# A change to a kernel

A Trainium2 kernel in raw Bass. Each change is traced through the code before it is run; then its result is given, and at the end why.

## The inputs

From the reference program:

~~~python
kernel_name = 'mk_decoder_postln_d1_seqx_r4_18b121'
~~~

The reference program's inputs, by name, type and shape:

~~~text
x: float32 [8, 112, 256]
ctx_1024: float32 [8, 375, 256]
mask_Bx1x1xS2_ff0: float32 [8, 1, 1, 375]
L0_attn_W1: float32 [256, 256]
L0_attn_b1: float32 [256]
L0_attn_W2: float32 [256, 256]
L0_attn_b2: float32 [256]
L0_attn_W3: float32 [256, 256]
L0_attn_b3: float32 [256]
L0_attn_W4: float32 [256, 256]
L0_attn_b4: float32 [256]
L0_xattn_cq_w: float32 [256, 256]
L0_xattn_cq_b: float32 [256]
L0_xattn_ck_w: float32 [256, 256]
L0_xattn_ck_b: float32 [256]
L0_xattn_cv_w: float32 [256, 256]
L0_xattn_cv_b: float32 [256]
L0_xattn_co_w: float32 [256, 256]
L0_xattn_co_b: float32 [256]
L0_xattn_co_g: float32 [256]
L0_xattn_co_be: float32 [256]
L0_xattn_sq_w: float32 [256, 256]
L0_xattn_sq_b: float32 [256]
L0_xattn_sk_w: float32 [256, 256]
L0_xattn_sk_b: float32 [256]
L0_xattn_sv_w: float32 [256, 256]
L0_xattn_sv_b: float32 [256]
L0_xattn_so_w: float32 [256, 256]
L0_xattn_so_b: float32 [256]
L0_xattn_so_g: float32 [256]
L0_xattn_so_be: float32 [256]
L0_xattn_fi_w: float32 [256, 1024]
L0_xattn_fi_b: float32 [1024]
L0_xattn_fo_w: float32 [1024, 256]
L0_xattn_fo_b: float32 [256]
L0_xattn_fo_g: float32 [256]
L0_xattn_fo_be: float32 [256]
L0_ffn_centroids: float32 [8, 256]
L0_ffn_gamma: float32 [8, 256]
L0_ffn_beta: float32 [8, 256]
L0_ffn_W1: float32 [8, 1024, 256]
L0_ffn_b1: float32 [8, 1024]
L0_ffn_W2: float32 [8, 256, 1024]
L0_ffn_b2: float32 [8, 256]
~~~

## The kernel

This version passes the check below. Parts that the changes do not touch are left out, as marked.

~~~python
import numpy as np
import concourse.bass as bass
from concourse import mybir
from contextlib import ExitStack, nullcontext
F32 = mybir.dt.float32
I32 = mybir.dt.int32
U32 = mybir.dt.uint32
ALU = mybir.AluOpType
ACT = mybir.ActivationFunctionType
AX = mybir.AxisListType
B, S, D, KX = 8, 112, 256, 375
H, HD = 16, 16
F, E = 1024, 8
C = D // 128
FC = F // 128
FEED = [((0, 1), 34), ((2, 3), 39), ((4, 5), 45), ((6,), 48), ((7,), 52)]
FN = max(len(batches) for batches, _ in FEED) * S
KP, KC = 125, 3
HG = 4
NG = H // HG
GROUPS = B * NG
HB = 128 // HD
VW = D + HD
EXTRA = (B * S - 1) // 128
TILES = E + EXTRA
XW = D + 4
ALPHA, TOKEN, MEAN, RSTD = range(D, XW)
NR = 6
RS, RP, RO = 4, 2, 2
EPS = 1e-5
FAR = 4096.0
COLS = dict(b1=0, b2=2, b3=4, cqb=6, ckb=8, cvb=10, sqb=12, skb=14, svb=16, fib=18, cog=26, cobe=28,
            sog=30, sobe=32, gamma=34, beta=50, moeb1=66, cent=130)
NCOLS = 146
ROWS = ["b4", "cob", "cog", "cobe", "sob", "sog", "sobe", "fob", "fog", "fobe"]
WEIGHTS = ["W1", "W2", "W3", "W4", "cq", "ck", "cv", "co", "sq", "sk", "sv", "so"]
def steps():
    ticks = {}
    def at(t, stage, i, rank):
        ticks.setdefault(t, []).append((rank, stage, i))
    for u in range(B):
        a = u if u < 4 else 4 * u - 9
        for rank, (stage, lag) in enumerate((("aqk", -9), ("av", -9), ("as", -8), ("at", -7), ("apv", -6), ("ay", -5),
                                             ("ab", -4), ("ax", -3))):
            at(a + lag, stage, u, 10 + rank)
        c = NG * u
        at(-4 if u == 0 else c - 2, "ckv", u, 30)
        for rank, (stage, i, lag) in enumerate((("cq", u, -2), ("cqb", C * u, -1), ("cqb", C * u + 1, 0),
                                                ("cob", u, 6), ("cot", u, 7), ("cy", u, 8), ("cb", u, 9), ("cx", u, 10),
                                                ("sqk", u, 11), ("sv", u, 11), ("sqb", C * u, 12), ("sqb", C * u + 1, 13),
                                                ("sob", u, 19), ("sot", u, 20), ("sy", u, 21), ("sb", u, 22), ("sx", u, 23))):
            at(c + lag, stage, i, 31 + rank)
        for g in range(NG):
            n = c + g
            for rank, (stage, lag) in enumerate((("cs", 0), ("ct", 1), ("ss", 13), ("cpv", 2), ("st", 14), ("spv", 15))):
                at(n + lag, stage, n, rank)
    for q, (batches, start) in enumerate(FEED):
        for f in range(FC):
            at(start, "f1", q * FC + f, 60 + f)
        for j, u in enumerate(batches):
            for rank, (stage, lag) in enumerate((("f2", 1), ("zf", 2), ("zb", 3), ("zn", 4), ("zx", 4), ("sc", 5), ("rk", 6))):
                at(start + lag + j, stage, u, 70 + rank)
    return [(stage, i) for t in sorted(ticks) for _, stage, i in sorted(ticks[t])]
STEPS = steps()
PLACE = {stage: n for n, stage in enumerate(STEPS)}
def number(increments):
    count, before = 0, {}
    for stage in STEPS:
        if stage[0] in increments:
            before[stage] = count
            count += increments[stage[0]]
    return before, count
OUT, N_OUT = number(dict(aqk=2 * C, av=1, apv=1, ay=1, ax=1, ckv=C + KC, cq=C, cpv=1, cob=1, cot=1, cy=1, cx=1,
                         sqk=2 * C, sv=1, spv=1, sob=1, sot=1, sy=1, sx=1, f2=1, zx=1, sc=1, rk=1))
SCORE, N_SCORE = number({"as": 1, "cs": HG, "ss": 1, "f1": 1})
PT, N_PT = number({"at": 1, "ct": KC, "st": 1})
OPENED, N_NORM = number(dict(ay=1, cy=1, sy=1, f2=1, zf=1))
FINISHED, _ = number(dict(ab=1, cb=1, sb=1, zf=1, zb=1))
FINISHES = dict(ay="ab", cy="cb", sy="sb", f2="zf", zf="zb")
PROBS, _ = number({"as": 1, "cs": HG, "ss": HG})
MASKED, _ = number({"cs": HG})
NEGMAX, _ = number({"as": 1, "ss": 1})
NORMED, _ = number({"at": 1})
SPREAD, _ = number({"cqb": 1, "sqb": 1})
RESID, _ = number(dict(ab=1, cb=1, sb=1))
HIDDEN, _ = number({"f1": 1})
KEPT, _ = number({"cq": 1})
def decoder_layer(nc, xT, xrow, ctxT, mask, weights, fi, fo, cols, rows, b2rows, moe, x_slots, x_more, out):
    ctx = ExitStack()
    with ctx:
        def sb(name, shape, dt=F32):
            return ctx.enter_context(nc.sbuf_tensor(name, shape, dt))
        def sem(name):
            return ctx.enter_context(nc.semaphore(name))
        MOE_WORDS = E * 2 * C * F
        ARENA = 48834
        arena = sb("arena", [128, ARENA])
        top = [0]
        def take(words):
            top[0] += words
            assert top[0] <= ARENA, top
            return arena[:, top[0] - words:top[0]]
        def ring(words, shape, n=2):
            names, sizes = shape
            return take(n * words).rearrange(f"p (r {' '.join(names)}) -> p r {' '.join(names)}", r=n, **dict(zip(names, sizes)))
        rows_T = (("c", "s"), (C, S))
        wA = take(4 * C * D).rearrange("p (w c n) -> p w c n", w=4, c=C)
        xT_sb = take(B * C * S).rearrange("p (b c s) -> p b c s", b=B, c=C)
        QTa, KTa, OTa = ring(C * S, rows_T), ring(C * S, rows_T), ring(C * S, rows_T)
        va = take(4 * D).rearrange("p (u v) -> p u v", u=4)
        probsA = take(2 * S).rearrange("p (r s) -> p r s", r=2)
        probsTA = take(2 * S).rearrange("p (r s) -> p r s", r=2)
        first_end = top[0]
        wC = take(4 * C * D).rearrange("p (w c n) -> p w c n", w=4, c=C)
        x1T = ring(C * S, rows_T, 4)
        QTc, OTc = ring(C * S, rows_T, 1), ring(C * S, rows_T, 1)
        keysT = take(2 * C * KX).rearrange("p (r c k) -> p r c k", r=2, c=C)
        context = take(2 * C * KX).rearrange("p (r c k) -> p r c k", r=2, c=C)
        values = take(2 * KC * VW).rearrange("p (r k v) -> p r k v", r=2, k=KC)
        masks = take(2 * KX).rearrange("p (r k) -> p r k", r=2)
        qheadsC = take(C * HB * S).rearrange("p (c h s) -> p c h s", c=C, h=HB)
        probsC = take(2 * HG * KX).rearrange("p (r k) -> p r k", r=2 * HG)
        probsTC = take(2 * KC * HG * S).rearrange("p (r k n) -> p r k n", r=2, k=KC)
        headsTC = take(2 * NG * S).rearrange("p (r g s) -> p r g s", r=2, g=NG)
        headsC = take(D)
        cross_end = top[0]
        wS = take(4 * C * D).rearrange("p (w c n) -> p w c n", w=4, c=C)
        x2T = ring(C * S, rows_T)
        QTs, KTs, OTs = ring(C * S, rows_T, 1), ring(C * S, rows_T), ring(C * S, rows_T, 1)
        vrows = take(2 * VW).rearrange("p (u v) -> p u v", u=2)
        qheadsS = take(C * HB * S).rearrange("p (c h s) -> p c h s", c=C, h=HB)
        probsS = take(2 * HG * S).rearrange("p (r k) -> p r k", r=2 * HG)
        probsTS = take(2 * HG * S).rearrange("p (r k n) -> p r k n", r=2, k=1)
        headsTS = take(2 * NG * S).rearrange("p (r g s) -> p r g s", r=2, g=NG)
        headsS = take(D)
        take(max(0, MOE_WORDS - top[0]))
        self_end = top[0]
        fi_sb = take(C * F).rearrange("p (c f) -> p c f", c=C)
        resid = take(B * D).rearrange("p (u d) -> p u d", u=B)
        ybuf = take(NR * D).rearrange("p (r d) -> p r d", r=NR)
        x3T = take(C * B * S).rearrange("p (c n) -> p c n", c=C)
        x5T = ring(C * S, rows_T)
        hiddenT = take(2 * FC * FN).rearrange("p (r f n) -> p r f n", r=2, f=FC)
        zero = arena[:, top[0] - XW:top[0]]
        fo_sb = take(FC * D).rearrange("p (f d) -> p f d", f=FC)
        spread = take(len(ROWS) * D).rearrange("p (r d) -> p r d", r=len(ROWS))
        R = {name: spread[0:S, i] for i, name in enumerate(ROWS)}
        W = {name: (wA, wC, wS)[i // 4][:, i % 4] for i, name in enumerate(WEIGHTS)}
        moe_w = arena[:, 0:MOE_WORDS].rearrange("p (e w) -> p e w", e=E)
        words = MOE_WORDS // E
        assert first_end >= words and cross_end >= 5 * words and self_end >= MOE_WORDS and E * D <= C * F, (first_end, cross_end, self_end)
        late = [MOE_WORDS]
        def take_late(words):
            late[0] += words
            assert late[0] <= ARENA
            return arena[:, late[0] - words:late[0]]
        b2_sb = take_late(E * D).rearrange("p (e d) -> p e d", e=E)
        xs = take_late(4 * XW).rearrange("p (r d) -> p r d", r=4)
        xsn = take_late(2 * D).rearrange("p (r d) -> p r d", r=2)
        xsT = take_late(2 * C * 128).rearrange("p (r c s) -> p r c s", r=2, c=C)
        hid = take_late(F).rearrange("p (h f) -> p h f", h=2)
        hidT = take_late(2 * F).rearrange("p (r f s) -> p r f s", r=2, f=FC)
        yrow = take_late(2 * D).rearrange("p (r d) -> p r d", r=2)
        ys = take_late(2 * D).rearrange("p (r d) -> p r d", r=2)
        xrows = sb("xrows", [128, B, XW])
        x1 = xrows[:, :, 0:D]
        consts = sb("consts", [128, NCOLS])
        ident = sb("ident", [128, 128])
        qmask = sb("qmask", [128, HB])
        negmax = {k: sb("negmax" + k, [128, B, h]) for k, h in (("a", 1), ("c", H), ("s", H))}
        sums = {k: sb("sums" + k, [128, B, h]) for k, h in (("a", 1), ("c", H), ("s", H))}
        recips = {k: sb("recips" + k, [128, B, h]) for k, h in (("a", 1), ("c", H), ("s", H))}
        stats = sb("stats", [128, NR, 6])
        stats5 = sb("stats5", [128, 6])
        meanvar = sb("meanvar", [128, NR, 2])
        vareps = sb("vareps", [128, NR, 1])
        rstd = sb("rstd", [128, NR, 1])
        scal = sb("scal", [128, 3])
        lower = sb("lower", [S, S])
        ones = sb("ones", [S, 128])
        rev = sb("rev", [128, E])
        token = sb("token", [128, B])
        first = sb("first", [128, B])
        best = sb("best", [128, B])
        ex = sb("ex", [128, B])
        marked = sb("marked", [128, E])
        onehot = sb("onehot", [128, B, E])
        chosen = sb("chosen", [128, B, E])
        ranked_for = sb("ranked_for", [128, E])
        rank = sb("rank", [128, B])
        ebase = sb("ebase", [128, B])
        spare = sb("spare", [128, 2, B])
        past = sb("past", [128, B])
        slotf = sb("slotf", [128, B])
        token_slot = sb("token_slot", [128, B], U32)
        token_slot2 = sb("token_slot2", [128, B], U32)
        thr = sb("thr", [128, E, EXTRA])
        over = sb("over", [128, E, EXTRA])
        nmore = sb("nmore", [128, E])
        ends = sb("ends", [128, E])
        base = sb("base", [128, E])
        rt = sb("rt", [128, B, E])
        tidx = sb("tidx", [128, EXTRA, E - 1])
        tge = sb("tge", [128, EXTRA, E - 1])
        tilef = sb("tilef", [128, EXTRA])
        tile_expert = sb("tile_expert", [128, EXTRA + 1], I32)
        tile_token = sb("tile_token", [128, TILES], U32)
        bank = [ctx.enter_context(nc.psum_tensor(f"bank{i}", [128, 512], F32)) for i in range(8)]
        score_bank, pt_bank, out_bank = bank[0:RS], bank[RS:RS + RP], bank[RS + RP:]
        def col(name, i=0, p=128):
            return consts[0:p, COLS[name] + i:COLS[name] + i + 1]
        w_first, w_second, w_cross, w_self, w_ffn = sem("w_first"), sem("w_second"), sem("w_cross"), sem("w_self"), sem("w_ffn")
        consts_in, rows_in, x_early_in, x_late_in, xrow_in, zero_in, moe_b2_in = [sem(n) for n in (
            "consts_in", "rows_in", "x_early_in", "x_late_in", "xrow_in", "zero_in", "moe_b2_in")]
        ctx_in, mask_in = (sem("ctx_in0"), sem("ctx_in1")), (sem("mask_in0"), sem("mask_in1"))
        setup, setup_dve, pool_setup, biases_added = sem("setup"), sem("setup_dve"), sem("pool_setup"), sem("biases_added")
        (out_full, out_free, score_full, pt_full, pt_free, scores_masked, negmax_ready, probs_ready, probs_normed,
         qheads_ready, stats_ready, vareps_ready, rstd_ready, norm_done, resid_ready, x1_biased, hidden_ready,
         dve_chain, pool_chain) = [sem(n) for n in (
            "out_full out_free score_full pt_full pt_free scores_masked negmax_ready probs_ready probs_normed "
            "qheads_ready stats_ready vareps_ready rstd_ready norm_done resid_ready x1_biased hidden_ready "
            "dve_chain pool_chain").split()]
        (e_chain, x5_stats, x5_vareps, x5_rstd, best_ready, exped, alphaed, picked, placed, scattered, totals, more_placed,
         more_scattered, moe_in0, t_normed, t_xT_full, t_xT_ready, t_rows_full, t_rows_copied, t_hid_full, t_hid_ready,
         t_y_full, t_y_added, t_stats, t_rstd, t_y_ready, y_sent) = [sem(n) for n in (
            "e_chain x5_stats x5_vareps x5_rstd best_ready exped alphaed picked placed scattered totals more_placed "
            "more_scattered moe_in0 t_normed t_xT_full t_xT_ready t_rows_full t_rows_copied t_hid_full t_hid_ready "
            "t_y_full t_y_added t_stats t_rstd t_y_ready y_sent").split()]
# ... lines 229 to 236 left out
        def group(n):
            u, g = divmod(n, NG)
            return u, g, g * HG // HB, (g * HG) % HB
        def further_tiles(engine, experts=True):
            engine.wait_ge(more_placed, 3)
            loaded = [engine.value_load(tile_expert[0:1, c:c + 1], min_val=0, max_val=E - 1)
                      for c in (*range(EXTRA if experts else 0), EXTRA)]
            return loaded[-1], loaded[:-1]
        def when_used(engine, used, j):
            return engine.If(used > j - E) if j >= E else nullcontext()
# ... lines 247 to 286 left out
        def _(pe):
            mm = nc.tensor.matmul
            def out_slot(n):
                if n >= RO:
                    pe.wait_ge(out_free, n - RO + 1)
                return out_bank[n % RO]
            def score_slot(n):
                if n >= RS:
                    pe.wait_ge(*score_release[n - RS])
                return score_bank[n % RS]
            def pt_slot(n):
                if n >= RP:
                    pe.wait_ge(pt_free, n - RP + 1)
                return pt_bank[n % RP]
            def project_T(slot, w, m, src, n=S):
                dst = out_slot(slot)
                for k in range(C):
                    last = mm(dst[:, 0:n], w[:, k, m * 128:(m + 1) * 128], src[:, k], start=k == 0, stop=k == C - 1)
                last.then_inc(out_full, 1)
            def project_rows(slot, src, w, rows=S):
                dst = out_slot(slot)
                for k in range(C):
                    last = mm(dst[0:rows, 0:D], src[:, k], w[:, k], start=k == 0, stop=k == C - 1)
                last.then_inc(out_full, 1)
            def transposed_rows(slot, src):
                dst = out_slot(slot)
                for m in range(C):
                    last = nc.tensor.transpose(dst[:, m * S:(m + 1) * S], src[:, m * 128:(m + 1) * 128], ident[0:S, 0:S])
                last.then_inc(out_full, 1)
# ... lines 316 to 483 left out
                        if j < E:
                            for f in range(FC):
                                for c in range(C):
                                    last = mm(bank[2 * (j % 2) + f // 4][:, f % 4 * 128:(f % 4 + 1) * 128],
                                              w1[:, c, f * 128:(f + 1) * 128], xsT[:, j % 2, c], start=c == 0, stop=c == C - 1)
                                if f % 4 == 3:
                                    last.then_inc(t_hid_full, 1)
                        else:
                            for half in range(2):
                                for c in range(C):
                                    last = mm(bank[2 * (j % 2) + half][:, :], xsT[:, j % 2, c], w1[:, c, half * 512:(half + 1) * 512],
                                              start=c == 0, stop=c == C - 1)
                                last.then_inc(t_rows_full, 1)
                j = t - 1
                if 0 <= j < TILES:
                    with when_used(pe, used, j):
                        pe.wait_ge(t_hid_ready, 2 * (j + 1))
                        if j == 1:
                            pe.wait_ge(more_placed, 1)
                        if j >= 2:
                            pe.wait_ge(t_y_added, j - 1)
                        w2 = moe_w[:, bass.ds(expert[j], 1), C * F:].rearrange("p e (f d) -> p (e f) d", f=FC)
                        for f in range(FC):
                            last = mm(bank[6 + j % 2][:, 0:D], hidT[:, j % 2, f], w2[:, f], start=f == 0, stop=f == FC - 1)
                        last.then_inc(t_y_full, 1)
                j = t
                if E <= j < TILES:
                    with when_used(pe, used, j):
                        for half in range(2):
                            pe.wait_ge(t_rows_copied, 2 * (j - E) + half + 1)
                            for f in range(4):
                                last = nc.tensor.transpose(bank[2 * (j % 2) + half][:, f * 128:(f + 1) * 128],
                                                           hid[:, half, f * 128:(f + 1) * 128], ident[:, :])
                            last.then_inc(t_hid_full, 1)
        @block.vector
        def _(dve):
            v = nc.vector
            chain = [0]
            def link(ins):
                chain[0] += 1
                ins.then_inc(dve_chain, 1)
            def linked():
                dve.wait_ge(dve_chain, chain[0])
            dve.wait_ge(setup, 1)
            v.reduce_sum(qmask[:, :], ident[:, :].rearrange("p (h d) -> p h d", d=HD), axis=AX.X).then_inc(setup_dve, 1)
            dve.wait_ge(setup_dve, 1)
            v.tensor_scalar(qmask[:, :], qmask[:, :], 1.0 / HD ** 0.5, None, ALU.mult).then_inc(setup_dve, 1)
            dve.wait_ge(setup, 6)
            dve.wait_ge(consts_in, 16)
            def full(n):
                dve.wait_ge(out_full, n + 1)
                return out_bank[n % RO]
            def open_norm(stage, i):
                k = OPENED[stage, i]
                if k >= NR:
                    was, wi = next(s for s, n in OPENED.items() if n == k - NR)
                    dve.wait_ge(norm_done, FINISHED[FINISHES[was], wi] + 1)
                    if was in ("cy", "sy"):
                        dve.wait_ge(out_full, OUT[was[0] + "x", wi] + 1)
                        dve.wait_ge(resid_ready, B + RESID[was[0] + "b", wi] + 1)
                return k
            def take_stats(k):
                v.bn_stats(stats[0:S, k % NR], ybuf[0:S, k % NR]).then_inc(dve_chain, 1)
                chain[0] += 1
                linked()
                v.bn_aggr(meanvar[0:S, k % NR], stats[0:S, k % NR]).then_inc(stats_ready, 1)
            for stage, i in STEPS:
                kind, slot = stage[0], OUT.get((stage, i))
                if stage in ("aqk", "sqk"):
                    q, kk, bq, bk = (QTa, KTa, "b1", "b2") if kind == "a" else (QTs, KTs, "sqb", "skb")
                    for n, (dst, bias) in enumerate(((q, bq), (kk, bk))):
                        for m in range(C):
                            src = full(slot + n * C + m)
                            if kind == "a" and n == 0:
                                v.tensor_scalar(dst[:, i % 2, m], src[:, 0:S], col(bias, m), 1.0 / D ** 0.5, ALU.add, ALU.mult)\
                                    .then_inc(out_free, 1)
                            else:
                                v.tensor_scalar(dst[:, i % 2 if dst is not QTs else 0, m], src[:, 0:S], col(bias, m), None, ALU.add).then_inc(out_free, 1)
                elif stage in ("av", "sv"):
                    src = full(slot)
                    dst = va[0:S, i % 4] if kind == "a" else vrows[0:S, i % 2, 0:D]
                    v.tensor_copy(dst, src[0:S, 0:D]).then_inc(out_free, 1)
                elif stage == "as":
                    s = SCORE[stage, i]
                    dve.wait_ge(score_full, s + 1)
                    v.tensor_reduce(negmax["a"][0:S, i], score_bank[s % RS][0:S, 0:S], AX.X, ALU.max, negate=True)\
                        .then_inc(negmax_ready, 1)
                elif stage == "at":
                    dve.wait_ge(probs_ready, PROBS["as", i] + 1)
                    link(v.reciprocal(recips["a"][0:S, i], sums["a"][0:S, i]))
                    linked()
                    v.tensor_scalar(probsA[0:S, i % 2], probsA[0:S, i % 2], recips["a"][0:S, i], None, ALU.mult)\
                        .then_inc(probs_normed, 1)
                elif stage in ("apv", "cot", "sot"):
                    src = full(slot)
                    dst, bias = {"a": (OTa, "b3"), "c": (OTc, "cvb"), "s": (OTs, "svb")}[kind]
                    r = i % 2 if kind == "a" else 0
                    v.tensor_scalar(dst[:, r, 0], src[:, 0:S], col(bias, 0), None, ALU.add)
                    v.tensor_scalar(dst[:, r, 1], src[:, S:2 * S], col(bias, 1), None, ALU.add).then_inc(out_free, 1)
                elif stage in ("ay", "cy", "sy", "f2"):
                    k = open_norm(stage, i)
                    src = full(slot)
                    made = {"ay": lambda: i, "cy": lambda: B + RESID["ab", i], "sy": lambda: B + RESID["cb", i],
                            "f2": lambda: B + RESID["sb", i]}[stage]()
                    dve.wait_ge(resid_ready, made + 1)
                    v.tensor_tensor(ybuf[0:S, k % NR], src[0:S, 0:D], resid[0:S, i], ALU.add).then_inc(out_free, 1)
                    dve.wait_ge(out_free, slot + 1)
                    take_stats(k)
                elif stage in ("ab", "cb", "sb", "zb"):
                    k = OPENED[{"a": "ay", "c": "cy", "s": "sy", "z": "zf"}[kind], i]
                    dve.wait_ge(rstd_ready, k + 1)
                    dst = x1[0:S, i] if kind in "az" else ybuf[0:S, k % NR]
                    v.tensor_scalar(dst, ybuf[0:S, k % NR], meanvar[0:S, k % NR, 0:1], rstd[0:S, k % NR], ALU.subtract, ALU.mult)\
                        .then_inc(norm_done, 1)
                elif stage in ("ax", "zx"):
                    src = full(slot)
                    dst = x1T[:, i % 4] if kind == "a" else x5T[:, i % 2]
                    v.tensor_copy(dst, src[:, 0:2 * S].rearrange("p (c s) -> p c s", c=C)).then_inc(out_free, 1)
                elif stage in ("cx", "sx"):
                    src = full(slot)
                    gain, shift = ("cog", "cobe") if kind == "c" else ("sog", "sobe")
                    for c in range(C):
                        dst = x2T[:, i % 2, c] if kind == "c" else x3T[:, c, i * S:(i + 1) * S]
                        last = v.tensor_scalar(dst, src[:, c * S:(c + 1) * S], col(gain, c), col(shift, c), ALU.mult, ALU.add)
                    last.then_inc(out_free, 1)
                elif stage == "ckv":
                    for m in range(C):
                        src = full(slot + m)
                        v.tensor_scalar(keysT[:, i % 2, m], src[:, 0:KX], col("ckb", m), None, ALU.add).then_inc(out_free, 1)
                    for c in range(KC):
                        src = full(slot + C + c)
                        v.tensor_copy(values[0:KP, i % 2, c, 0:D], src[0:KP, 0:D]).then_inc(out_free, 1)
                elif stage == "cq":
                    for m in range(C):
                        src = full(slot + m)
                        v.tensor_scalar(QTc[:, 0, m], src[:, 0:S], col("cqb", m), None, ALU.add).then_inc(out_free, 1)
                elif stage in ("cqb", "sqb"):
                    u, m = divmod(i, C)
                    dve.wait_ge(out_free, OUT["cq", u] + C if kind == "c" else OUT["sqk", u] + C)
                    if u >= 1:
                        n = NG * (u - 1) + NG // C * (m + 1) - 1
                        dve.wait_ge(score_full, SCORE[kind + "s", n] + (HG if kind == "c" else 1))
                    q, dst = (QTc, qheadsC) if kind == "c" else (QTs, qheadsS)
                    v.tensor_tensor(dst[:, m], q[:, 0, m:m + 1].to_broadcast([128, HB, S]),
                                    qmask[:, :].unsqueeze(2).to_broadcast([128, HB, S]), ALU.mult).then_inc(qheads_ready, 1)
                elif stage == "cs":
                    u, g, m, h = group(i)
                    if g == 0:
                        dve.wait_ge(mask_in[u % 2], 16 * (u // 2 + 1))
                    if i >= 2:
                        dve.wait_ge(pt_full, PT["ct", i - 2] + KC)
                    for j in range(HG):
                        s = SCORE[stage, i] + j
                        dve.wait_ge(score_full, s + 1)
                        v.tensor_tensor_reduce(out=probsC[0:S, (i % 2) * HG + j], in0=score_bank[s % RS][0:S, 0:KX], in1=masks[0:S, u % 2],
                                               scale=-1.0, scalar=3.0e38, op0=ALU.add, op1=ALU.min,
                                               accum_out=negmax["c"][0:S, u, g * HG + j:g * HG + j + 1]).then_inc(scores_masked, 1)
                elif stage == "ss":
                    u, g, m, h = group(i)
                    s = SCORE[stage, i]
                    dve.wait_ge(score_full, s + 1)
                    v.tensor_reduce(negmax["s"][0:S, u, g * HG:(g + 1) * HG],
                                    score_bank[s % RS][0:S, 0:HG * S].rearrange("p (j s) -> p j s", j=HG), AX.X, ALU.max,
                                    negate=True).then_inc(negmax_ready, 1)
                elif stage in ("cpv", "spv"):
                    u, g = divmod(i, NG)
                    src = full(slot)
                    v.tensor_copy((headsTC if kind == "c" else headsTS)[:, u % 2, g], src[:, 0:S]).then_inc(out_free, 1)
                elif stage in ("cob", "sob"):
                    src = full(slot)
                    dve.wait_ge(probs_ready, PROBS[kind + "s", NG * i + NG - 1] + HG)
                    link(v.reciprocal(recips[kind][0:S, i], sums[kind][0:S, i]))
                    linked()
                    v.tensor_tensor((headsC if kind == "c" else headsS)[0:S].rearrange("p (h d) -> p h d", d=HD),
                                    src[0:S, :].rearrange("p (h d) -> p h d", d=2 * HD)[:, :, 0:HD],
                                    recips[kind][0:S, i].unsqueeze(2).to_broadcast([S, H, HD]), ALU.mult).then_inc(out_free, 1)
                elif stage == "zf":
                    kf = OPENED["f2", i]
                    dve.wait_ge(rstd_ready, kf + 1)
                    k = open_norm(stage, i)
                    link(v.scalar_tensor_tensor(ybuf[0:S, kf % NR], ybuf[0:S, kf % NR], meanvar[0:S, kf % NR, 0:1], R["fog"],
                                                ALU.subtract, ALU.mult))
                    linked()
                    dve.wait_ge(x1_biased, KEPT["cq", i] + 1)
                    v.scalar_tensor_tensor(ybuf[0:S, k % NR], ybuf[0:S, kf % NR], rstd[0:S, kf % NR], x1[0:S, i],
                                           ALU.mult, ALU.add).then_inc(norm_done, 1)
                    dve.wait_ge(norm_done, FINISHED[stage, i] + 1)
                    take_stats(k)
                elif stage == "zn":
                    dve.wait_ge(norm_done, FINISHED["zb", i] + 1)
                    link(v.bn_stats(stats5[0:S], x1[0:S, i]))
                    linked()
                    v.bn_aggr(xrows[0:S, i, MEAN:MEAN + 2], stats5[0:S]).then_inc(x5_stats, 1)
                elif stage == "sc":
                    src = full(slot)
                    if i == 0:
                        dve.wait_ge(setup, 18)
                    v.tensor_reduce(best[0:S, i:i + 1], src[0:S, 0:E], AX.X, ALU.max).then_inc(best_ready, 1)
                    dve.wait_ge(best_ready, i + 1)
                    v.scalar_tensor_tensor(marked[0:S], src[0:S, 0:E], best[0:S, i:i + 1], rev[0:S], ALU.is_equal, ALU.mult)\
                        .then_inc(out_free, 1)
                    dve.wait_ge(out_free, slot + 1)
                    link(v.tensor_reduce(first[0:S, i:i + 1], marked[0:S], AX.X, ALU.max))
                    linked()
                    link(v.tensor_scalar(onehot[0:S, i], marked[0:S], first[0:S, i:i + 1], None, ALU.is_equal))
                    linked()
                    if i:
                        v.tensor_tensor(chosen[0:S, i], chosen[0:S, i - 1], onehot[0:S, i], ALU.add).then_inc(picked, 1)
                    else:
                        v.tensor_copy(chosen[0:S, i], onehot[0:S, i]).then_inc(picked, 1)
                    link(v.tensor_scalar(ebase[0:S, i:i + 1], first[0:S, i:i + 1], -128.0, 128.0 * E, ALU.mult, ALU.add))
                    dve.wait_ge(exped, i + 1)
                    link(v.tensor_scalar(ex[0:S, i:i + 1], ex[0:S, i:i + 1], 1.0, 2.0, ALU.add, ALU.mult))
                    linked()
                    v.reciprocal(xrows[0:S, i, ALPHA:ALPHA + 1], ex[0:S, i:i + 1]).then_inc(alphaed, 1)
                elif stage == "rk":
                    src = full(slot)
                    v.tensor_tensor_reduce(out=ranked_for[0:S], in0=src[0:S, 0:E], in1=onehot[0:S, i], scale=1.0, scalar=0.0,
                                           op0=ALU.mult, op1=ALU.add, accum_out=rank[0:S, i:i + 1]).then_inc(out_free, 1)
                    dve.wait_ge(out_free, slot + 1)
                    link(v.tensor_scalar(past[0:S, i:i + 1], rank[0:S, i:i + 1], 127.5, FAR, ALU.is_gt, ALU.mult))
                    linked()
                    link(v.scalar_tensor_tensor(slotf[0:S, i:i + 1], rank[0:S, i:i + 1], ebase[0:S, i:i + 1], past[0:S, i:i + 1],
                                                ALU.add, ALU.max))
                    linked()
                    v.tensor_scalar(token_slot[0:S, i:i + 1], slotf[0:S, i:i + 1], spare[0:S, 0, i:i + 1], None, ALU.min).then_inc(placed, 1)
            dve.wait_ge(out_free, N_OUT)
            def place_rest():
                ec = [0]
                def elink(ins):
                    ec[0] += 1
                    ins.then_inc(e_chain, 1)
                    dve.wait_ge(e_chain, ec[0])
                dve.wait_ge(totals, 1)
                v.tensor_tensor(over[:, :, :], bank[7][:, 0:E].unsqueeze(2).to_broadcast([128, E, EXTRA]), thr[:, :, :], ALU.is_gt)\
                    .then_inc(more_placed, 1)
                dve.wait_ge(more_placed, 1)
                elink(v.reduce_sum(nmore[:, :], over[:, :, :], axis=AX.X))
                elink(v.tensor_copy(ends[:, 0:1], nmore[:, 0:1]))
                for e in range(1, E):
                    elink(v.tensor_tensor(ends[:, e:e + 1], ends[:, e - 1:e], nmore[:, e:e + 1], ALU.add))
                elink(v.tensor_tensor(base[:, :], ends[:, :], nmore[:, :], ALU.subtract))
                elink(v.tensor_scalar(base[:, :], base[:, :], 128.0, -128.0, ALU.mult, ALU.add))
                elink(v.tensor_tensor(rt[0:S], onehot[0:S], base[0:S].unsqueeze(1).to_broadcast([S, B, E]), ALU.mult))
                elink(v.reduce_sum(slotf[0:S], rt[0:S], axis=AX.X))
                elink(v.tensor_tensor(slotf[0:S], slotf[0:S], rank[0:S], ALU.add))
                elink(v.tensor_scalar(past[0:S], rank[0:S], 127.5, FAR, ALU.is_lt, ALU.mult))
                elink(v.tensor_tensor(slotf[0:S], slotf[0:S], past[0:S], ALU.max))
                v.tensor_tensor(token_slot2[0:S], slotf[0:S], spare[0:S, 1], ALU.min).then_inc(more_placed, 1)
                elink(v.tensor_tensor(tge[:, :, :], tidx[:, :, :], ends[:, 0:E - 1].unsqueeze(1).to_broadcast([128, EXTRA, E - 1]),
                                      ALU.is_ge))
                elink(v.reduce_sum(tilef[:, :], tge[:, :, :], axis=AX.X))
                v.tensor_copy(tile_expert[:, EXTRA:], ends[:, E - 1:])
                v.tensor_copy(tile_expert[:, 0:EXTRA], tilef[:, :]).then_inc(more_placed, 1)
            expert = list(range(E))
            def normalise_tile(j):
                dve.wait_ge(tile_in[j % 4], 16 * (j // 4 + 1))
                x = xs[:, j % 4]
                if j >= 2:
                    dve.wait_ge(t_xT_full, j - 1)
                v.tensor_scalar(xsn[:, j % 2], x[:, 0:D], x[:, MEAN:MEAN + 1], x[:, RSTD:RSTD + 1], ALU.subtract, ALU.mult)\
                    .then_inc(t_normed, 1)
                v.tensor_copy(tile_token[:, j:j + 1], x[:, TOKEN:TOKEN + 1])
            def gain_tile(j):
                dve.wait_ge(t_xT_full, j + 1)
                if j >= 2:
                    dve.wait_ge(*((t_hid_full, 2 * (j - 1)) if j - 2 < E else (t_rows_full, 2 * (j - 1 - E))))
                for c in range(C):
                    g = consts[:, bass.ds(expert[j] * C + COLS["gamma"] + c, 1)]
                    b = consts[:, bass.ds(expert[j] * C + COLS["beta"] + c, 1)]
                    last = v.tensor_scalar(xsT[:, j % 2, c], bank[4 + j % 2][:, c * 128:(c + 1) * 128], g, b, ALU.mult, ALU.add)
                last.then_inc(t_xT_ready, 1)
            def add_tile(j):
                if j == 0:
                    dve.wait_ge(moe_b2_in, 16)
                if j >= 2:
                    dve.wait_ge(t_y_ready, j - 1)
                dve.wait_ge(t_y_full, j + 1)
                v.tensor_tensor(yrow[:, j % 2], bank[6 + j % 2][:, 0:D],
                                b2_sb[:, bass.ds(expert[j], 1)].rearrange("p e d -> p (e d)"), ALU.add).then_inc(t_y_added, 1)
                dve.wait_ge(t_y_added, j + 1)
                link(v.scalar_tensor_tensor(yrow[:, j % 2], yrow[:, j % 2], xs[:, j % 4, ALPHA:ALPHA + 1], xs[:, j % 4, 0:D],
                                            ALU.mult, ALU.add))
                linked()
                link(v.bn_stats(stats[:, j % NR], yrow[:, j % 2]))
                linked()
                v.bn_aggr(meanvar[:, j % NR], stats[:, j % NR]).then_inc(t_stats, 1)
            def finish_tile(j):
                dve.wait_ge(t_rstd, j + 1)
                if j >= 2:
                    dve.wait_ge(y_sent, 16 * (j - 1))
                v.tensor_scalar(ys[:, j % 2], yrow[:, j % 2], meanvar[:, j % NR, 0:1], rstd[:, j % NR], ALU.subtract, ALU.mult)\
                    .then_inc(t_y_ready, 1)
            normalise_tile(0)
            normalise_tile(1)
            used = None
            for t in range(-1, TILES + 2):
                for j, step in ((t + 1, gain_tile), (t + 2 if t >= 0 else -1, normalise_tile), (t - 1, add_tile), (t - 2, finish_tile)):
                    if 0 <= j < TILES:
                        with when_used(dve, used, j):
                            step(j)
                if t == 0:
                    place_rest()
                    used, more = further_tiles(dve)
                    expert += more
        @block.scalar
        def _(act):
            a = nc.scalar
            act.wait_ge(w_first, 16)
            act.dma_start(wC, weights[:, 4:8]).then_inc(w_cross, 16)
            act.dma_start(spread[0:S].rearrange("p r d -> p (r d)"), rows.to_broadcast([S, len(ROWS) * D])).then_inc(rows_in, 16)
            act.dma_start(wS, weights[:, 8:12]).then_inc(w_self, 16)
            act.dma_start(fi_sb, fi).then_inc(w_ffn, 16)
            act.dma_start(fo_sb, fo).then_inc(w_ffn, 16)
            act.wait_ge(consts_in, 16)
            for stage, i in STEPS:
                kind = stage[0]
                if stage == "as":
                    if i >= 2:
                        act.wait_ge(pt_full, PT["at", i - 2] + 1)
                    act.wait_ge(negmax_ready, NEGMAX[stage, i] + 1)
                    a.activation(probsA[0:S, i % 2], score_bank[SCORE[stage, i] % RS][0:S, 0:S], ACT.Exp,
                                 bias=negmax["a"][0:S, i], accum_out=sums["a"][0:S, i]).then_inc(probs_ready, 1)
                elif stage == "at":
                    if i >= 2:
                        act.wait_ge(out_full, OUT["apv", i - 2] + 1)
                    act.wait_ge(pt_full, PT[stage, i] + 1)
                    a.activation(probsTA[0:S, i % 2], pt_bank[PT[stage, i] % RP][0:S, 0:S], ACT.Copy).then_inc(pt_free, 1)
                elif stage in ("cs", "ss"):
                    u, g, m, h = group(i)
                    if stage == "ss":
                        if i >= 2:
                            act.wait_ge(pt_full, PT["st", i - 2] + 1)
                        act.wait_ge(negmax_ready, NEGMAX[stage, i] + 1)
                    for j in range(HG):
                        at = g * HG + j
                        if stage == "cs":
                            act.wait_ge(scores_masked, MASKED[stage, i] + j + 1)
                            src = dst = probsC[0:S, (i % 2) * HG + j]
                        else:
                            src, dst = score_bank[SCORE[stage, i] % RS][0:S, j * S:(j + 1) * S], probsS[0:S, (i % 2) * HG + j]
                        a.activation(dst, src, ACT.Exp, bias=negmax[kind][0:S, u, at:at + 1], scale=-1.0 if kind == "c" else 1.0,
                                     accum_out=sums[kind][0:S, u, at:at + 1]).then_inc(probs_ready, 1)
                elif stage in ("ct", "st"):
                    kc, kp, probsT = (KC, KP, probsTC) if kind == "c" else (1, S, probsTS)
                    if i >= 2:
                        act.wait_ge(out_full, OUT[kind + "pv", i - 2] + 1)
                    for c in range(kc):
                        act.wait_ge(pt_full, PT[stage, i] + c + 1)
                        a.activation(probsT[0:kp, i % 2, c], pt_bank[(PT[stage, i] + c) % RP][0:kp, 0:HG * S], ACT.Copy)\
                            .then_inc(pt_free, 1)
                elif stage == "f1":
                    q, f = divmod(i, FC)
                    if f == 0 and q == 0:
                        act.wait_ge(zero_in, 16 * TILES)
                    elif f == 0 and q >= 2:
                        act.wait_ge(out_full, OUT["f2", FEED[q - 2][0][-1]] + 1)
                    n = len(FEED[q][0]) * S
                    act.wait_ge(score_full, SCORE[stage, i] + 1)
                    a.activation(hiddenT[:, q % 2, f, 0:n], score_bank[SCORE[stage, i] % RS][:, 0:n], ACT.Gelu, bias=col("fib", f))\
                        .then_inc(hidden_ready, 1)
                elif stage == "sc":
                    act.wait_ge(best_ready, i + 1)
                    a.activation(ex[0:S, i:i + 1], best[0:S, i:i + 1], ACT.Exp, scale=-1.0).then_inc(exped, 1)
            expert, used = list(range(E)), None
            for j in range(TILES):
                if j == E:
                    used, more = further_tiles(act)
                    expert += more
                with when_used(act, used, j):
                    if j >= E:
                        for half in range(2):
                            act.wait_ge(t_rows_full, 2 * (j - E) + half + 1)
                            if j > E:
                                act.wait_ge(t_hid_full, 2 * (j - 1) + half + 1)
                            a.activation(hid[:, half], bank[2 * (j % 2) + half][:, :], ACT.Copy).then_inc(t_rows_copied, 1)
                    if j >= 2:
                        act.wait_ge(t_y_full, j - 1)
                    for half in range(2):
                        act.wait_ge(t_hid_full, 2 * j + half + 1)
                        for f in range(4):
# ... lines 865 to 869 left out
        def _(pool):
# ... lines 871 to 911 left out
            def inverse_deviation(k, rows, stats_sem, ready_sem, n, eps=0):
                pool.wait_ge(stats_sem, n + 1)
                g.tensor_tensor(vareps[0:rows, k % NR], meanvar[0:rows, k % NR, 1:2], scal[0:rows, eps:eps + 1], ALU.add).then_inc(vareps_ready, 1)
                vareps_count[0] += 1
                pool.wait_ge(vareps_ready, vareps_count[0])
                g.tensor_tensor(rstd[0:rows, k % NR], vareps[0:rows, k % NR], scal[0:rows, 1:2], ALU.pow).then_inc(ready_sem, 1)
# ... lines 918 to 921 left out
            for stage, i in STEPS:
# ... lines 923 to 931 left out
                elif stage == "zn":
                    pool.wait_ge(x5_stats, i + 1)
                    g.tensor_tensor(xrows[0:S, i, RSTD:RSTD + 1], xrows[0:S, i, RSTD:RSTD + 1], scal[0:S, 0:1], ALU.add)\
                        .then_inc(x5_vareps, 1)
# ... lines 936 to 974 left out
def kernel(**inputs):
# ... lines 976 to 979 left out
    def chunks(w):
        return w.reshape(-1, 128, w.shape[-1]).transpose(1, 0, 2)
    def columns(v):
        return v.reshape(-1, 128).T
# ... lines 984 to 1008 left out
    ap = {n: nc.dram_tensor(n, v.shape, mybir.dt.from_np(v.dtype), kind="ExternalInput").ap() for n, v in arrays.items()}
    x_slots = nc.dram_tensor("x_slots", ((E + B) * 128, XW), F32, kind="Internal").ap()
    x_more = nc.dram_tensor("x_more", ((EXTRA + B) * 128, XW), F32, kind="Internal").ap()
    out = nc.dram_tensor("out", (B * S + 128, D), F32, kind="ExternalOutput").ap()
# ... lines 1013 to 1016 left out
~~~

## The check

Each version is built for the chip and then run in the instruction-level simulator with its race detector on. The run must end, and the outputs must be finite and agree with the reference within bounds. A version can fail by a data race, a semaphore race, a deadlock, NaN or inf, wrong values, a read of memory that it has not written, or a refusal by the build. The simulator fills memory that was never written with NaN and refuses most reads of bytes that still belong to an earlier tile. The race detector takes semaphore waits and drains, with what follows from them, as order. Queue order serves between TensorE's matmuls and transposes, except in the row-tile case below; on another engine it does not order a compute instruction's write after an earlier compute instruction's read, whatever the distance. It also counts as data races, when nothing orders them, two engines on one PSUM bank and 32-partition quadrant, reads included; two matmuls from different row tiles of one tiling mode into one bank and quadrant; and two Pool instructions in which different Q7 cores both read or both write the same 16 partitions, the cores being counted from each operand's start partition. A wait on an engine's compute instruction covers its earlier compute instructions. Most reads of SBUF or PSUM bytes last written under another tensor's name are refused, padding included.

## Change 1, to the kernel above

~~~diff
--- before.py
+++ after.py
@@ -26,7 +26,7 @@
 XW = D + 4
 ALPHA, TOKEN, MEAN, RSTD = range(D, XW)
 NR = 6
-RS, RP, RO = 4, 2, 2
+RS, RP, RO = 2, 2, 4
 EPS = 1e-5
 FAR = 4096.0
 COLS = dict(b1=0, b2=2, b3=4, cqb=6, ckb=8, cvb=10, sqb=12, skb=14, svb=16, fib=18, cog=26, cobe=28,
~~~

### Trace

1. One hunk, one line: `RS, RP, RO = 4, 2, 2` becomes `2, 2, 4`. Through `score_bank, pt_bank, out_bank = bank[0:RS], bank[RS:RS + RP], bank[RS + RP:]`, score goes from banks 0-3 to 0-1, pt from 4-5 to 2-3, out from 6-7 to 4-7. The waits `out_free >= n - RO + 1` and `score_release[n - RS]` change distance. The MoE tail's literal bank numbers stay.

2. Space and indices. 2+2+4 = 8 banks, so the slices are full and `n % RO` reaches at most 3. No SBUF shape uses RS, RP or RO. Operands keep their shapes: the widest score is `KX` = 375 columns, and 4*112 = 448 in `ss`, within 512 fp32.

3. Out ring. `out_slot(n)` waits `out_free >= n - 3` from n = 4. Slot 0 is bank 4, slot 3 is bank 7, slot 4 returns to bank 4 and waits for 1. Each printed DVE consumer increments `out_free` once per slot, in slot order: `aqk` 4, `ckv` 5, `apv` on its second read only. A wait on the second covers the first. Per batch the counts are 8 + 11 + 4 + 13 + 4 = 40, so N_OUT = 320. Slot 160 waits for 157, slot 319 for 316. Reuse is ordered.

4. Does one `cs` group, with HG = 4 scores, hang on a two-bank ring? At `cs` 0 the third matmul needs the first score's release. The printed DVE code reads score j after `score_full >= s + 1` and increments `scores_masked` after each j, not after the group. So score 0 is masked while PE stands at j = 2, if the table names that increment. DVE needs only `mask_in` and `pt_full` of `ct` i-2, both earlier. In a middle trip, `cs` 9 follows `ss` of the tick before; its release needs ACT, whose waits name earlier stages. The walk in STEPS order therefore advances. The table `score_release` itself is in left-out lines.

5. `f1` uses 8 scores per q. With two banks, f = 2 needs the release of f = 0, which is ACT's `hidden_ready`. ACT waits at q = 0 for `zero_in`, as with four banks at f = 4, and at q >= 2 for `f2` of q-2: q = 2 starts at tick 45, while `f2` of batch 1 ran at 36. No cycle.

6. Does ACT read a score bank while DVE does? `as` and `ss` have ACT wait on `negmax_ready`, which follows DVE's read; `cs` has ACT read SBUF `probsC`. One reader at a time in each bank.

7. Tail, banks 4 and 5. They were pt banks and are now out banks; rk6 is slot 316 (bank 4), zx7 317 (bank 5), sc7 318, rk7 319. PE transposes `xsn` into `bank[4 + j % 2]`. DVE passes `dve.wait_ge(out_free, N_OUT)` before `normalise_tile(0)` increments `t_normed`. The transpose consumes `xsn`, so its input exists only after all 320 reads are complete; PE's own wait on `t_normed` is left out.

8. Tail, banks 0-3. Tile 0's hidden goes to banks 0-1, tile 1's to 2-3. Banks 2-3 were score and now have ACT's `st` copies as last readers. Those copies feed `spv` through `probsTS`, so PE must have seen `pt_free` long before. Banks 0-1 end with `f1`, whose `hiddenT` feeds `f2`. Also `xsT` comes from DVE after N_OUT.

9. Tail, banks 6-7. Slots 318 and 319 land in 6 and 7 under both settings (319 % 2 = 1, 319 % 4 = 3). The `totals` matmul into bank 7 therefore meets the same last reader, rk7, as before. The PE lines for it are left out.

10. Could a larger RO remove an order that data needed? PE reading DVE's output could have leaned on `out_slot`. The pair zx7 = 317 and sc7 = 318 shows otherwise: with RO = 2, slot 318 waits only for 317 frees, which excludes zx7, so an explicit wait was already needed. DVE's `cq` overwrite of `QTc` is ordered by PE's use of `qheads` at an earlier `cs`, independent of RO. `headsC` and `OTc` are rewritten after a later `out_full`, and the Trainium skill says matmuls complete in program order.

11. Forecast: no printed line breaks. The riskiest new access is the tail's transpose into bank 4, formerly pt; `dve.wait_ge(out_free, N_OUT)` ahead of `normalise_tile(0)` closes it. What remains open is an implicit dependence in left-out PE stages.

Verdict before the run: it passes the check (chance of passing: 82 in 100).

### Result

The version failed with a data race.

~~~text
RaceCondition: Single-core race (core 0)
WRITE(stats5) without proper synchronization with prior op READ(stats5) which is DVE instruction #806, but this WRITE is only synchronized with DVE instructions through #805.
Prior Instruction I-5790 : DVE BNStatsAggregate wait:S[dve_chain]>=72 out=[dt.float32@xrows_set+778:[[2080, 112], [1, 2]]] in=[dt.float32@stats5_set:[[6, 112], [1, 6]]]  update:S[x5_stats]++1
Current Instruction I-5801 : DVE BNStats wait:S[norm_done]>=30 out=[dt.float32@stats5_set:[[6, 112], [1, 6]]] in=[dt.float32@xrows_set+780:[[2080, 112], [1, 256]]]  update:S[dve_chain]++1
~~~

## Trying a fix

The message sets `zn` 3's `bn_stats`, writing `stats5` after `norm_done` >= 30, against `zn` 2's `bn_aggr`, DVE #806, reading it. `linked()` covers only `bn_stats`, through #805; `bn_aggr` increments `x5_stats`, for which DVE never waits. The order was borrowed. Call `zx` 2's slot s: `spv` 29 takes s+1 and `sot` 6 takes s+2 before `zn` 3. With RO = 2, PE's s+2 needed s+1 frees, including `zx` 2's, issued after `bn_aggr`; DVE's `full(s+2)` brought that back. With RO = 4 it needs only s-1, so the changed ring line exposed the race. The repair can make each `zn` wait for the previous `bn_aggr`. Waiting on `x5_stats` does so directly, independent of rings. Other printed DVE scratch, `marked`, `ranked_for` and `stats`, already has completion waits before reuse.

~~~diff
--- before.py
+++ after.py
@@ -672,4 +672,6 @@
                 elif stage == "zn":
                     dve.wait_ge(norm_done, FINISHED["zb", i] + 1)
+                    if i:
+                        dve.wait_ge(x5_stats, i)
                     link(v.bn_stats(stats5[0:S], x1[0:S, i]))
                     linked()
~~~

The `zn` stages run for i = 0 to 7 in order, and each printed `bn_aggr` increments `x5_stats` once, so count i names exactly the previous reader. That increment is earlier in DVE's own order, so no cycle arises, and no memory or count changes. The remaining risk is a second order borrowed from RO = 2 in left-out PE or Pool lines, which this first race could have hidden; the printed stages show none. Chance of passing: 86 in 100.

The patched version passed the check.

The patched version passed (it was not run on a chip), so no other order borrowed from RO = 2 shows. For the check the patch cures the fault. A wait right after `bn_aggr` would also do. "each printed `bn_aggr` increments `x5_stats` once" holds only in `zn`: `take_stats` uses `stats_ready`, `add_tile` uses `t_stats`.

## Why change 1 failed

The check's rule decides: on an engine other than TensorE, queue order does not order a compute instruction's write after an earlier compute instruction's read. Before the change, a wait of the two-deep out ring carried that order by accident.

A chip is likely unharmed: the Trainium skill's PSUM page calls VectorE's queue strict FIFO, its Vector page describes a flush after each op, and `zx`, `spv` and `sot` intervene (not run).

On a chip. Only the checker objects to this; by the code and the pages no harm to the result on a chip follows (not run).

The trace in hindsight. Step 10 went wrong: "Could a larger RO remove an order that data needed?" It tested PE reading DVE output, then a few buffers (`QTc`, `headsC`, `OTc`), and missed a buffer that DVE both reads and rewrites. `stats5`, unlike `stats`, has no ring index, and DVE's code had no wait on `x5_stats`. Listing the out slots from `steps()` would have shown it. Between `zn` 0 and `zn` 1, tick 39 brings `spv` 24, `sqk` 7, `sv` 7, `sob` 5 and `sx` 4, eight slots after `zx` 0, so the first trip hides the fault.

Step 4 also says "`cs` 9 follows `ss` of the tick before", but `cs` 9 is at tick 9 and `ss` starts at tick 13. Step 11's "no printed line breaks" falls with step 10: the write that breaks is in the printed `zn` lines. The counts in step 3 (40 per batch, 320 in all) stand.

To carry over. When a ring shared by many stages is deepened, list every buffer that a non-TensorE engine reads and later rewrites with no other wait between the two, and count the ring slots from the first one after each read up to the next write; a wait that came through the ring vanishes once the depth reaches that count (here three slots: depth 2 kept the wait, depth 4 lost it).
